# A change to a kernel

A Trainium2 kernel in raw Bass. Each change is traced through the code before it is run; then its result is given, and at the end why.

## The inputs

From the reference program:

~~~python
kernel_name = 'mk_seq_preln_d1_jaxref_r4_5c19c4'
~~~

The reference program's inputs, by name, type and shape:

~~~text
L0_attn_x: float32 [16, 512, 512]
L0_attn_Wq: float32 [256, 512]
L0_attn_Wk: float32 [256, 512]
L0_attn_Wv: float32 [512, 512]
L0_attn_Wog: float32 [512, 512]
L0_attn_Wig: float32 [8, 512]
L0_attn_big: float32 [8]
L0_attn_Wfg: float32 [8, 512]
L0_attn_bfg: float32 [8]
L0_attn_gamma: float32 [8, 64]
L0_attn_Wout: float32 [512, 512]
L0_ffn_w1: float32 [2048, 512]
L0_ffn_b1: float32 [2048]
L0_ffn_w2: float32 [512, 2048]
L0_ffn_b2: float32 [512]
~~~

## The kernel

This version passes the check below. Parts that the changes do not touch are left out, as marked.

~~~python
from contextlib import ExitStack
import concourse.bass as bass
from concourse import mybir
F32 = mybir.dt.float32
F16 = mybir.dt.float16
I32 = mybir.dt.int32
ALU = mybir.AluOpType
ACT = mybir.ActivationFunctionType
AX = mybir.AxisListType
RMAX = bass.bass_isa.ReduceOp.max
RADD = bass.bass_isa.ReduceOp.add
P = 128
CAP = 15.0
MLSTM_EPS = 1e-6
LN_EPS = 1e-5
# ... lines 16 to 22 stand in the diff
class Chain:
    def __init__(self, b, per):
        self.b, self.per, self.n = b, per, 0
    def next(self):
        self.n += 1
        assert self.n <= self.per, self.n
        return at(self.b, self.per, self.n)
DVE_L, DVE_A = 3, 6 + 4 + 4 * 5 + 4 + 2
POOL_A = 4
def block_program(nc, x, Wq, Wk, Wv, Wog, Wig, big, Wfg, bfg, gamma, Wout, w1, b1, w2, b2, out):
    B, S, D = x.shape
    QK, DV_ALL = Wq.shape[0], Wv.shape[0]
    NH, DHV = gamma.shape
    DQ = QK // NH
    FF = w1.shape[0]
    T = S // P
    KD = D // P
    NF = FF // P
    HG = NH * DQ // P
    H4 = NH // HG
    VA = DHV + 1
    GATE_F = 32
    GROWS = GATE_F + NH
    ROW_C, ROW_EM, ROW_G = range(3)
# ... lines 47 to 54 stand in the diff
    U_HT, U_Y, U_X = (14, 15, 16, 20), (17, 21, 24, 25), (18, 19, 22, 23)
    PA_USES = 26
    PS_USES = (1 + NH // 2, NH // 2)
# ... lines 58 to 61 left out
    gate_r = nc.dram_tensor("gate_r", (B, NH, S), F32, kind="Internal").ap()
    gate_w = nc.dram_tensor("gate_w", (B, NH, LATE), F32, kind="Internal").ap()
    with ExitStack() as ctx:
        def sb(name, shape, dt=F32):
            return ctx.enter_context(nc.sbuf_tensor(name, shape, dt))
        def pb(name):
            return ctx.enter_context(nc.psum_tensor(name, [P, 2, 512], F32))
        def sem(name):
            return ctx.enter_context(nc.semaphore(name))
        wT = sb("wT", [P, 2, KD, 4 * D], F16)
        wgT = sb("wgT", [P, 2, KD, GROWS], F16)
        w1T = sb("w1T", [P, KD, FF], F16)
        w2T = sb("w2T", [P, NF, D], F16)
        b1c = sb("b1c", [P, NF])
        b2r = sb("b2r", [P, D])
        gate_bias = sb("gate_bias", [GROWS, 1])
        ident = sb("ident", [P, P])
        ident16 = sb("ident16", [P, P], F16)
        causal = sb("causal", [P, P])
# ... lines 81 to 90 stand in the diff
        thr = sb("thr", [P, 4])
        xin = sb("xin", [P, T, D])
        xres = sb("xres", [P, T, D])
        x1b = sb("x1b", [P, T, D])
# ... lines 95 to 106 left out
        g32 = sb("g32", [P, 2, S])
# ... lines 108 to 116 left out
        th, ge = qT[0:GROWS, 0, :], qT[0:NH, 1, :]
# ... lines 118 to 123 left out
        def qst(b):
            return xres[:, :, :].bitcast(F16).rearrange("p t (a s) -> p (t a) s", s=S) if isinstance(b, int) and b == 0 \
                else gT[:, HI, NF - NH:NF, :]
# ... lines 127 to 140 stand in the diff
        s_wfree = [sem(f"s_wfree{n}") for n in range(4)]
        s_abs = sem("s_abs")
# ... lines 143 to 154 left out
        pa_free = [sem("pa_free0"), sem("pa_free1")]
# ... lines 156 to 184 left out
        def pa_done(b, use):
            return at(b, PA_USES // 2, (KD + use - skipped(b, use)) // 2 + 1)
        def x_use(b, k):
            return (b - 1, U_X[k]) if not (isinstance(b, int) and b == 0) else (-1, k + PA_USES - KD)
        def ps_done(b, n):
            return at(b, PS_USES[n % 2], PS_USES[n % 2] - NH // 2 + n // 2 + 1)
# ... lines 191 to 194 left out
        def tok(t):
            return slice(t * P, (t + 1) * P)
        def per_head(ap, n):
            return ap.rearrange("p (a h) -> p a h", h=H4).unsqueeze(3).to_broadcast([P, HG, H4, n])
        def heads(j):
# ... lines 200 to 208 stand in the diff
            return x2T[:, LO, u % 4, :]
        def pair_bank(q):
            return pf[:, q % 2, :].bitcast(F16).rearrange("p (u k c) -> p u k c", u=2, c=P)
        block = ctx.enter_context(nc.Block())
# ... lines 213 to 234 stand in the diff
                else:
                    sp.wait_ge(pf_fill, at(b - 1, PF_USES, U_T2 + KD))
                sp.dma_start(xres[:, :, :], x[b].rearrange("(t p) d -> p t d", p=P)).then_inc(res_loaded, 16)
            def gate_rows(b):
                sp.wait_ge(r_ok, at(b, 1, 1))
                sp.dma_start(gate_r[b], th[0:NH, :]).then_inc(r_stored, 16)
                sp.wait_ge(gate_act, at(b, 5, 4))
                sp.dma_start(gate_w[b], ge[:, 0:LATE]).then_inc(w_stored, 16)
                if not (isinstance(b, int) and b == 0):
                    sp.wait_ge(ph_fill, at(b, PH_USES, 0))
                sp.wait_ge(r_stored, at(b, 16, 16))
# ... lines 246 to 249 left out
                sp.wait_ge(w_stored, at(b, 16, 16))
                for h in range(H4):
                    for g in range(HG):
                        sp.dma_start(qw[h * DQ:(h + 1) * DQ, g, :],
                                     gate_w[b, g * H4 + h, :].partition_broadcast(DQ)).then_inc(w_loaded, 16)
            def next_x(b):
                sp.wait_ge(pa_fill, pa_filled(*x_use(b, KD - 1)))
                sp.dma_start(xin[:, :, :], x[b + 1].rearrange("(t p) d -> p t d", p=P)).then_inc(x_loaded, 16)
            def store(fb):
                for t in range(T):
                    use = U_F2 + t
                    sp.wait_ge(pf_free[use % 2], pf_done(fb, use))
                    sp.dma_start(out[fb, tok(t), :], x1b[:, t, :]).then_inc(out_stored[t], 16)
            next_x(0)
            gate_rows(0)
            for n in range(4):
                sp.wait_ge(s_tern, 4 * (n + 1))
                sp.dma_start(rows[:, 4 * n:4 * n + 4, :],
                             w2.rearrange("(n p) (c d) -> p n c d", p=P, d=D)[:, n, :, :]).then_inc(s_w12[1][n], 16)
# ... lines 269 to 278 left out
            for t in range(T):
                sp.wait_ge(out_stored[t], 16 * B)
        @block.gpsimd
        def _(pool):
            nc.gpsimd.memset(gate_bias[:, :], 0.0)
            nc.gpsimd.memset(th, 0.0).then_inc(s_const, 1)
            nc.gpsimd.memset(ident[:, :], 0.0)
            nc.gpsimd.memset(causal[:, :], 0.0)
# ... lines 287 to 293 stand in the diff
            nc.gpsimd.affine_select(out=ident[:, :], in_=ident[:, :], compare_op=ALU.not_equal, fill=1.0,
                                    base=0, pattern=[[-1, P]], channel_multiplier=1)
            nc.gpsimd.affine_select(out=causal[:, :], in_=causal[:, :], compare_op=ALU.is_ge, fill=MASKED,
                                    base=0, pattern=[[1, P]], channel_multiplier=-1)
            nc.gpsimd.affine_select(out=own_head[:, :], in_=own_head[:, :], compare_op=ALU.is_ge, fill=0.0,
                                    base=0, pattern=[[-DQ, H4]], channel_multiplier=1).then_inc(s_pchain, 1)
            pool.wait_ge(s_pchain, 2)
            nc.gpsimd.affine_select(out=own_head[:, :], in_=own_head[:, :], compare_op=ALU.is_ge, fill=0.0,
                                    base=DQ - 1, pattern=[[DQ, H4]], channel_multiplier=-1)
            nc.gpsimd.tensor_copy(ident16[:, :], ident[:, :]).then_inc(s_ident, 1)
            def w_sum(n):
                pool.wait_ge(s_asum, n + 1)
                nc.gpsimd.partition_all_reduce(thr[:, 1:2], thr[:, 0:1], P, RADD).then_inc(s_allsum, 1)
            def layer_norm(b):
                pool.wait_ge(var1, at(b, 1, 1))
                nc.gpsimd.tensor_tensor(rstd1[:, :], ve1[:, :], half[:, 0:T], ALU.pow).then_inc(rstd1_ok, 1)
            def ternary_low():
                for u in range(0, UNITS, 2):
# ... lines 312 to 315 left out
                    nc.gpsimd.tensor_scalar(low(u), rows[:, u, :], thr[:, 3:4], None, ALU.is_le).then_inc(s_low[0], 1)
            def decay(b):
                for n in range(NH // 2):
# ... lines 319 to 321 left out
                    nc.gpsimd.tensor_tensor(rows_of, rows_of,
                                            causal[:, :].unsqueeze(1).to_broadcast([P, 2 * T, P]),
                                            ALU.add).then_inc(masked, 1)
            def weigh_queries(b):
                pool.wait_ge(fcol_ok, at(b, 1, 1))
                pool.wait_ge(pa_free[(U_Q + 1) % 2], pa_done(b, U_Q + 1))
                pool.wait_ge(pa_free[U_Q % 2], pa_done(b, U_Q))
                nc.gpsimd.tensor_tensor(qw[:, :, :], qw[:, :, :], qT[:, :, P:S], ALU.mult).then_inc(qw_ok, 1)
            def head_norm(b, j):
                pool.wait_ge(hvar_ok, at(b, T, j + 1))
                nc.gpsimd.tensor_tensor(hinv[:, :], hvar[:, :], half[:, :], ALU.pow).then_inc(pool_a, 1)
                pool.wait_ge(pool_a, at(b, POOL_A, j + 1))
                hc = by_head(cent[j % 2])
                nc.gpsimd.tensor_tensor(hc, hc, per_head(hinv[:, :], DHV), ALU.mult).then_inc(hn_ok, 1)
            def gated_lo(b, j):
                pool.wait_ge(ho_hi, at(b, T, j + 1))
                nc.gpsimd.tensor_tensor(hoT[:, LO, :, tok(j)], hog[j % 2].rearrange("p (k s) -> p k s", s=P),
                                        hoT[:, HI, :, tok(j)], ALU.subtract).then_inc(ho_lo, 1)
            def residual_bias(b, t):
                use = U_Y[t]
                pool.wait_ge(pa_free[use % 2], pa_done(b, use))
                if not (isinstance(b, int) and b == 0):
                    pool.wait_ge(out_stored[t], at(b, 16, 0))
                nc.gpsimd.tensor_tensor(x1b[:, t, :], xres[:, t, :], b2r[:, :], ALU.add).then_inc(x1b_ok, 1)
            def layer_norm2(b):
# ... lines 347 to 354 stand in the diff
                first = isinstance(b, int) and b == 0
                decay(b)
                if first:
# ... lines 358 to 361 left out
                if first:
# ... lines 363 to 376 left out
            with pool.Fori(1, B - 1) as b:
                sequence(b, True)
# ... lines 379 to 399 stand in the diff
                for n in ns:
                    if n % 2 == 0:
                        act.wait_ge(s_w12[w][n // 2], 16)
                    if w == 0 and n == 0:
                        act.wait_ge(gate_act, 5)
                    else:
                        act.wait_ge(s_abs, UNITS // 2 * w + n)
                    if w == 1 and n == 0:
                        act.wait_ge(s_asum, 1)
                    nc.scalar.activation(g32[:, :, :], rows[:, 2 * n:2 * n + 2, :], ACT.Abs,
                                         accum_out=asum[:, n:n + 1]).then_inc(s_abs, 1)
            def ternary_out(w, pairs):
                for q in pairs:
                    act.wait_ge(s_ufill, UNITS // 2 * w + q + 1)
                    if w == 0:
                        dst = w1T[:, :, 2 * q * P:(2 * q + 2) * P].rearrange("p k (u c) -> p u k c", c=P)
                        src = pair_bank(q)
                    else:
                        dst = w2T[:, 8 * (q % 2):8 * (q % 2) + 8, q // 2 * P:(q // 2 + 1) * P]
                        src = pair_bank(q).rearrange("p u k c -> p (u k) c")
                    nc.scalar.activation(dst, src, ACT.Copy).then_inc(pf_free[q % 2], 1)
            def split_hi(b, ks):
                for k in ks:
                    when, use = x_use(b, k)
                    act.wait_ge(pa_fill, pa_filled(when, use))
# ... lines 425 to 430 stand in the diff
                act.wait_ge(gate_dve, at(b, 4, 1))
                nc.scalar.activation(ge, ge, ACT.Exp).then_inc(gate_act, 1)
# ... lines 433 to 445 stand in the diff
                act.wait_ge(pa_fill, pa_filled(b, use))
                nc.scalar.activation(vaug[:, t, :, 0:DHV], pa[:, use % 2, :].rearrange("p (h v) -> p h v", v=DHV),
                                     ACT.Copy, scale=evac[:, W_V:W_V + 1]).then_inc(pa_free[use % 2], 1)
            def output_gate(b, *ns):
                for n in ns:
                    use = U_O + n
                    act.wait_ge(pa_fill, pa_filled(b, use))
                    nc.scalar.activation(sigT[:, n, :], pa[:, use % 2, :], ACT.Copy,
                                         scale=evac[:, W_O:W_O + 1]).then_inc(pa_free[use % 2], 1)
            def sigmoids(b):
                for n in (U_O + 2, U_O + 3):
                    act.wait_ge(pa_free[n % 2], pa_done(b, n))
                nc.scalar.activation(sigT[:, :, :], sigT[:, :, :], ACT.Sigmoid).then_inc(sig_ok, 1)
            def gate_columns(b):
                act.wait_ge(ph_fill, at(b, PH_USES, U_GT + 1))
                nc.scalar.activation(gtok[:, :, :, :], ph[:, 0, :].rearrange("p (t a h) -> p t a h", t=T, h=32)[:, :, 0:3, 0:NH],
                                     ACT.Copy).then_inc(ph_free, 1)
            def keys(b, *ns):
                for n in ns:
                    use = U_K + n
                    act.wait_ge(pa_fill, pa_filled(b, use))
                    nc.scalar.activation(kT[:, n, :], pa[:, use % 2, :], ACT.Copy,
                                         scale=evac[:, W_QK:W_QK + 1]).then_inc(pa_free[use % 2], 1)
            def queries(b, *ns):
# ... lines 470 to 472 left out
                for n in ns:
                    use = U_Q + n
                    act.wait_ge(pa_fill, pa_filled(b, use))
                    nc.scalar.activation(qT[:, n, :], pa[:, use % 2, :], ACT.Copy,
                                         scale=evac[:, W_GELU:W_GELU + 1]).then_inc(pa_free[use % 2], 1)
# ... lines 478 to 486 left out
            def split2_hi(fb, ks):
                for k in ks:
                    act.wait_ge(pf_fill, at(fb, PF_USES, U_T2 + k + 1))
                    nc.scalar.activation(x2T[:, HI, k, :], pf[:, (U_T2 + k) % 2, :], ACT.Copy,
                                         scale=X_SCALE).then_inc(x2_hi, 1)
            def gelu(fb, f):
# ... lines 493 to 498 left out
                nc.scalar.activation(g32[:, f % 2, :], pf[:, use % 2, :], ACT.Gelu, bias=b1c[:, f:f + 1],
                                     scale=1.0 / X_SCALE).then_inc(pf_free[use % 2], 1)
                act.wait_ge(pf_free[use % 2], pf_done(fb, use))
                nc.scalar.activation(gT[:, HI, f, :], g32[:, f % 2, :], ACT.Copy,
                                     scale=wscale[:, W_GELU:W_GELU + 1]).then_inc(g_hi, 1)
            def squares(b, j):
                act.wait_ge(ph_free, at(b, PH_USES, U_H + j + 1))
                nc.scalar.activation(square, cent[j % 2].rearrange("p (a s) -> p a s", a=2), ACT.Square).then_inc(sq_ok, 1)
            def gated_hi(b, j):
                use = U_HT[j]
                act.wait_ge(pa_free[use % 2], pa_done(b, use))
                nc.scalar.activation(hoT[:, HI, :, tok(j)], hog[j % 2].rearrange("p (k s) -> p k s", s=P),
                                     ACT.Copy).then_inc(ho_hi, 1)
            def sequence(b, fb, ahead):
                gates(b)
                run_f = fb is not None
                if run_f:
                    keys(b, 0, 1)
# ... lines 517 to 532 stand in the diff
                output_gate(b, 1)
                if run_f:
# ... lines 535 to 537 left out
                if run_f:
# ... lines 539 to 541 left out
                if run_f:
# ... lines 543 to 567 left out
                gated_hi(b, 3)
                ternary2(6)
# ... lines 570 to 578 stand in the diff
            sequence(B - 1, B - 2, False)
            split2_hi(B - 1, range(KD))
            act.wait_ge(gs_ok, at(B - 1, NF, 0))
            for f in range(NF):
# ... lines 583 to 646 stand in the diff
                for u in units:
                    by_pool = w == 0 and u % 2 == 0
                    if not by_pool:
                        if u >= 4 or w > 0:
                            dve.wait_ge(s_tern, UNITS * w + u - 3)
                        nc.vector.tensor_scalar(low(u), rows[:, u, :], thr[:, 3:4], None, ALU.is_le).then_inc(s_low[1], 1)
# ... lines 653 to 655 left out
                    nc.vector.scalar_tensor_tensor(tern(u), rows[:, u, :], thr[:, 2:3], low(u), ALU.is_ge,
                                                   ALU.subtract).then_inc(s_tern, 1)
            def mean_var(st, mean, dif, dev, order, ch):
                nc.vector.tensor_tensor(mean[:, :], st[:, :, 1], st[:, :, 4], ALU.add)
                nc.vector.tensor_tensor(dif[:, :], st[:, :, 1], st[:, :, 4], ALU.subtract)
                nc.vector.tensor_tensor(dev[:, :], st[:, :, 2], st[:, :, 5], ALU.add).then_inc(order, 1)
                dve.wait_ge(order, ch.next())
                nc.vector.tensor_scalar(mean[:, :], mean[:, :], 0.5, None, ALU.mult)
                nc.vector.scalar_tensor_tensor(dif[:, :], dif[:, :], 0.25, dif[:, :], ALU.mult, ALU.mult)
                nc.vector.tensor_scalar(dev[:, :], dev[:, :], 1.0 / D, LN_EPS, ALU.mult, ALU.add).then_inc(order, 1)
                dve.wait_ge(order, ch.next())
# ... lines 667 to 680 left out
            def split_lo(b, ks):
                for k in ks:
                    when, use = x_use(b, k)
                    dve.wait_ge(x_hi, at(b, KD, k + 1))
                    nc.vector.scalar_tensor_tensor(xT[:, LO, k, :], pa[:, use % 2, :], X_SCALE, xT[:, HI, k, :],
                                                   ALU.mult, ALU.subtract).then_inc(pa_free[use % 2], 1)
            def gate_decay(b, ch, between):
                dve.wait_ge(pa_free[U_GATE % 2], pa_done(b, U_GATE))
                nc.vector.tensor_scalar(ge, th[GATE_F:GROWS, :], CAP, None, ALU.mult).then_inc(dve_a, 1)
                dve.wait_ge(dve_a, ch.next())
                nc.vector.scalar_tensor_tensor(ge, ge, -1.0, ge, ALU.mult, ALU.min).then_inc(gate_dve, 1)
                nc.vector.tensor_scalar(gi, th[0:NH, :], CAP, None, ALU.mult)
                nc.vector.tensor_scalar(gf, th[GATE_F:GROWS, :], CAP, 0.0, ALU.mult, ALU.min)
                between[0]()
                dve.wait_ge(gate_act, at(b, 5, 1))
                nc.vector.tensor_scalar(gu, ge, 1.0, None, ALU.add).then_inc(gate_dve, 1)
                dve.wait_ge(gate_dve, at(b, 4, 2))
                nc.vector.scalar_tensor_tensor(ge, gu, 1.0, ge, ALU.subtract, ALU.subtract).then_inc(dve_a, 1)
                dve.wait_ge(dve_a, ch.next())
                nc.vector.tensor_tensor(gf, gf, ge, ALU.add).then_inc(dve_a, 1)
                dve.wait_ge(dve_a, ch.next())
                dve.wait_ge(gate_act, at(b, 5, 2))
                nc.vector.tensor_tensor(gf, gf, gl, ALU.subtract).then_inc(dve_a, 1)
                dve.wait_ge(dve_a, ch.next())
                nc.vector.tensor_tensor_scan(gu, gf, gi, 0.0, ALU.add, ALU.max).then_inc(gate_dve, 1)
                for j in range(T):
                    last = nc.vector.tensor_tensor_scan(gl[:, tok(j)], one[0:NH, :].to_broadcast([NH, P]), gf[:, tok(j)], 0.0,
                                                        ALU.mult, ALU.add)
                last.then_inc(dve_a, 1)
                dve.wait_ge(dve_a, ch.next())
                nc.vector.tensor_tensor(th[0:NH, :], gl, gu, ALU.subtract).then_inc(r_ok, 1)
                nc.vector.tensor_tensor(stack[0:NH, :], gi, gl, ALU.subtract).then_inc(dve_a, 1)
                dve.wait_ge(dve_a, ch.next())
                dve.wait_ge(r_ok, at(b, 1, 1))
                chunks = (NH, T - 1, P)
                nc.vector.tensor_tensor(ge[:, 0:LATE].rearrange("h (c s) -> h c s", s=P),
                                        th[0:NH, P:S].rearrange("h (c s) -> h c s", s=P),
                                        gu[:, P - 1:LATE:P].unsqueeze(2).to_broadcast(list(chunks)), ALU.add)
                nc.vector.tensor_tensor(gf[:, 0:LATE].rearrange("h (c s) -> h c s", s=P),
                                        stack[0:NH, 0:LATE].rearrange("h (c s) -> h c s", s=P),
                                        th[0:NH, P - 1:LATE:P].unsqueeze(2).to_broadcast(list(chunks)),
                                        ALU.add).then_inc(gate_dve, 1)
                between[1]()
# ... lines 724 to 812 left out
            def residual(b, t, ch):
# ... lines 814 to 822 left out
                if t == T - 1:
                    mean_var(st2, mean2, dif2, dev2, dve_a, ch)
                    nc.vector.tensor_tensor(ve2[:, :], dif2[:, :], dev2[:, :], ALU.add).then_inc(var2, 1)
            def norm2_apply(fb, tiles):
                dve.wait_ge(rstd2_ok, at(fb, 1, 1))
                for t in tiles:
                    dve.wait_ge(x1b_ok, at(fb, T, t + 1))
                    nc.vector.tensor_scalar(xres[:, t, :], xres[:, t, :], mean2[:, t:t + 1], rstd2[:, t:t + 1],
                                            ALU.subtract, ALU.mult).then_inc(xn2_ok, 1)
            def split2_lo(fb, ks):
                for k in ks:
                    use = U_T2 + k
                    dve.wait_ge(x2_hi, at(fb, KD, k + 1))
                    nc.vector.scalar_tensor_tensor(x2T[:, LO, k, :], pf[:, use % 2, :], X_SCALE, x2T[:, HI, k, :],
                                                   ALU.mult, ALU.subtract).then_inc(pf_free[use % 2], 1)
            def gelu_lo(fb, f):
                dve.wait_ge(g_hi, at(fb, NF, f + 1))
                nc.vector.scalar_tensor_tensor(gT[:, LO, f, :], g32[:, f % 2, :], wscale[:, W_GELU:W_GELU + 1],
                                               gT[:, HI, f, :], ALU.mult, ALU.subtract).then_inc(gs_ok, 1)
            def result(fb, t):
# ... lines 843 to 845 left out
                nc.vector.scalar_tensor_tensor(x1b[:, t, :], pf[:, use % 2, :], winv[:, W_GELU:W_GELU + 1], x1b[:, t, :],
                                               ALU.mult, ALU.add).then_inc(pf_free[use % 2], 1)
# ... lines 848 to 858 stand in the diff
                    if h == 1:
                        keys_first(b)
                        chunk_decay(b)
                dve.wait_ge(k_ok, at(b, H4, H4))
                split_parts(b, ca, U_Q, qT[:, :, :])
                for h in range(H4):
                    if run_f and h % 2 == 0:
                        split2_lo(fb, (h, h + 1))
                    stack_heads(qst(b), (HI, LO, HI, LO), h, kq_ok)
# ... lines 868 to 910 left out
                if ahead:
                    split_lo(b + 1, (0, 1))
                gated(b, 3)
                ternary2(12, 13)
                residual(b, 1, ca)
                if ahead:
                    split_lo(b + 1, (2, 3))
                ternary2(14, 15)
                residual(b, 2, ca)
                done(3)
                residual(b, 3, ca)
# ... lines 922 to 934 stand in the diff
            sequence(B - 1, B - 2, False)
            norm2_apply(B - 1, range(T))
# ... lines 937 to 940 left out
                result(B - 1, t)
# ... lines 942 to 966 stand in the diff
                    pe.wait_ge(s_tern, 2 * n + 2)
# ... lines 968 to 973 left out
            def take_pa(b, use):
                count = pa_taken(b, use)
                if not (isinstance(count, int) and count == 0):
                    pe.wait_ge(pa_free[use % 2], count)
# ... lines 978 to 1015 left out
            def gate_columns(b):
                take_ph(b, U_GT)
                pe.wait_ge(gate_act, at(b, 5, 5))
                for t in range(T):
                    last = nc.tensor.transpose(ph[:, 0, t * P:t * P + STACK], stack[:, tok(t)],
                                               ident[0:STACK, 0:STACK])
                last.then_inc(ph_fill, 1)
# ... lines 1023 to 1101 left out
            def down(fb, t, fs):
                bank = take_pf(fb, U_F2 + t) if fs[0] == 0 else pf[:, (U_F2 + t) % 2, :]
                for f in fs:
                    if t == 0 and (f % 4 == 0 or f >= NF - 4):
                        pe.wait_ge(gs_ok, at(fb, NF, max(f + 1, min(f + 4, NF - 4))))
                    for part in (HI, LO):
                        last = nc.tensor.matmul(bank, gT[:, part, f, tok(t)], w2T[:, f, :],
                                                start=(f == 0 and part == HI), stop=(f == NF - 1 and part == LO))
# ... lines 1110 to 1113 left out
            def sequence(b, fb, ahead):
                def hidden(*fs):
                    if fb is not None:
                        for f in fs:
                            up(fb, f)
# ... lines 1119 to 1132 stand in the diff
                    if fb is not None and n in (1, 2):
                        transposes2(fb, (2 * n - 2, 2 * n - 1))
# ... lines 1135 to 1138 left out
                for n in range(NH):
                    if n != 1:
                        scores(b, max(n, 1))
                    if fb is None:
# ... lines 1143 to 1181 left out
                    transposes(b + 1, (3,))
                model(3, QUARTER[3])
# ... lines 1184 to 1191 stand in the diff
            sequence(B - 1, B - 2, False)
            transposes2(B - 1, range(KD))
# ... lines 1194 to 1197 left out
_INS = ["x", "Wq", "Wk", "Wv", "Wog", "Wig", "big", "Wfg", "bfg", "gamma", "Wout"]
_FFN = ["w1", "b1", "w2", "b2"]
# ... lines 1200 to 1213 left out
~~~

## The check

Each version is built for the chip and then run in the instruction-level simulator with its race detector on. The run must end, and the outputs must be finite and agree with the reference within bounds. A version can fail by a data race, a semaphore race, a deadlock, NaN or inf, wrong values, a read of memory that it has not written, or a refusal by the build. The simulator fills memory that was never written with NaN and refuses most reads of bytes that still belong to an earlier tile. The race detector takes semaphore waits and drains, with what follows from them, as order. Queue order serves between TensorE's matmuls and transposes, except in the row-tile case below; on another engine it does not order a compute instruction's write after an earlier compute instruction's read, whatever the distance. It also counts as data races, when nothing orders them, two engines on one PSUM bank and 32-partition quadrant, reads included; two matmuls from different row tiles of one tiling mode into one bank and quadrant; and two Pool instructions in which different Q7 cores both read or both write the same 16 partitions, the cores being counted from each operand's start partition. A wait on an engine's compute instruction covers its earlier compute instructions. Most reads of SBUF or PSUM bytes last written under another tensor's name are refused, padding included.

## Change 1, to the kernel above

~~~diff
--- before.py
+++ after.py
@@ -16,7 +16,8 @@
 MASKED = -30000.0
 X_SCALE = 2.0 ** 11
 H_SCALE = 2.0 ** 12
-TOP = 2.0 ** 14
+TOP = 2.0 ** 15
+TINY = 2.0 ** -100
 HI, LO = 0, 1
 def at(b, per, k):
     return b * per + k
@@ -47,8 +48,10 @@
     STACK = 2 * 32 + NH
     UNITS = FF * D // (P * D)
     LATE = S - P
-    C_QK, C_V, C_O, C_OUT = 0, D, 2 * D, 3 * D
-    W_QK, W_V, W_O, W_OUT, W_GATE, W_GELU = range(6)
+    G_V, G_QK, G_O, G_OUT = range(4)
+    C_V, C_QK, C_O, C_OUT = (g * D for g in range(4))
+    W_GATE, W_V, W_QK, W_O, W_OUT, W_GELU, GAMMA = range(7)
+    EARLY, LATER = slice(W_GATE, W_QK), slice(W_QK, GAMMA)
     assert (T, KD, HG, QK, DV_ALL) == (4, 4, 2, 256, D)
     HEADS = [g * H4 + h for h in range(H4) for g in range(HG)]
     U_GATE, U_V, U_K, U_Q, U_O, U_KLAST = 0, 1, 5, 7, 9, 13
@@ -81,10 +84,12 @@
         own_head = sb("own_head", [P, H4])
         one = sb("one", [P, 1])
         half = sb("half", [P, NH])
-        amax = sb("amax", [P, 6])
-        pow2 = sb("pow2", [P, 6])
+        peak = sb("peak", [P, 7])
+        bound = sb("bound", [P, 7])
+        floor2 = sb("floor2", [P, 6])
         wscale = sb("wscale", [P, 6])
         winv = sb("winv", [P, 6])
+        gcol = sb("gcol", [P, KD])
         split_scale = sb("split_scale", [P, 2])
         evac = sb("evac", [P, 6])
         asum = sb("asum", [P, UNITS // 2])
@@ -127,14 +132,17 @@
         rows = gT[:, :, :, :].bitcast(F32).rearrange("p a n s -> p (a n s)").rearrange("p (n s) -> p n s", s=D)
         pa, pf, ps, ph = pb("pa"), pb("pf"), pb("ps"), pb("ph")
         s_wload = [sem(f"s_wload{g}") for g in range(5)]
-        s_small = sem("s_small")
+        s_bias, s_small = sem("s_bias"), sem("s_small")
         s_w12 = [[sem(f"s_w{w}load{n}") for n in range(4)] for w in (1, 2)]
         s_const = sem("s_const")
         s_ident = sem("s_ident")
         s_pchain = sem("s_pchain")
         s_dchain = sem("s_dchain")
-        s_amax = sem("s_amax")
+        s_sums = sem("s_sums")
+        s_peak = sem("s_peak")
         s_allmax = sem("s_allmax")
+        s_bound = sem("s_bound")
+        s_rbound = sem("s_rbound")
         s_scales = sem("s_scales")
         s_whi = sem("s_whi")
         s_wfill = sem("s_wfill")
@@ -200,9 +208,12 @@
             return ph[:, :, 0:H4 * VA].rearrange("p a (h v) -> p a h v", v=VA)[:, :, :, 0:DHV]
         def by_head(ap):
             return ap.rearrange("p (a h v) -> p a h v", a=HG, h=H4)
-        wbank = [pa[:, 0, :], pa[:, 1, :], ps[:, 0, :], ps[:, 1, :]]
-        W_BANKS = 4 * KD + 1
-        W_READ = [(W_BANKS - n + 3) // 4 for n in range(4)]
+        wbank = [ps[:, 0, :], ps[:, 1, :], pf[:, 0, :], pf[:, 1, :]]
+        USES_V, USE_GATE, USES_QK, USES_O, USES_OUT = range(4), 4, range(5, 9), range(9, 13), range(13, 17)
+        def weight_use(n):
+            return (None, None) if n == USE_GATE else divmod(n - (n > USE_GATE), KD)
+        def w_read(n):
+            return n // 4 + 1
         def tern(u):
             return x2T[:, HI, u % 4, :]
         def low(u):
@@ -213,22 +224,23 @@
         @block.sync
         def _(sp):
             sp.dma_start(xin[:, :, :], x[0].rearrange("(t p) d -> p t d", p=P)).then_inc(x_loaded, 16)
-            for g, parts in enumerate(((Wq, Wk), (Wv,), (Wog,), (Wout,))):
+            for g, parts in enumerate(((Wv,), (Wq, Wk), (Wog,), (Wout,))):
                 n = 4 * g
                 for w in parts:
                     k = w.shape[0] // P
                     sp.dma_start(rows[:, n:n + k, :], w.rearrange("(n p) d -> p n d", p=P)).then_inc(s_wload[g], 16)
                     n += k
-                if g == 0:
+                if g == G_V:
                     sp.wait_ge(s_const, 1)
                     sp.dma_start(th[0:NH, :], Wig).then_inc(s_wload[4], 16)
                     sp.dma_start(th[GATE_F:GROWS, :], Wfg).then_inc(s_wload[4], 16)
-                    sp.dma_start(gate_bias[0:NH, :], big.unsqueeze(1)).then_inc(s_small, 16)
-                    sp.dma_start(gate_bias[GATE_F:GROWS, :], bfg.unsqueeze(1)).then_inc(s_small, 16)
-                    sp.dma_start(g32[:, 0, :], gamma.rearrange("h v -> (h v)").partition_broadcast(P)).then_inc(s_small, 16)
-                    sp.dma_start(b2r[:, :], b2.partition_broadcast(P)).then_inc(s_small, 16)
-                    sp.dma_start(b1c[:, :], b1.rearrange("(n p) -> p n", p=P),
-                                 allow_slow_non_contiguous=True).then_inc(s_small, 16)
+                    sp.dma_start(gate_bias[0:NH, :], big.unsqueeze(1)).then_inc(s_bias, 16)
+                    sp.dma_start(gate_bias[GATE_F:GROWS, :], bfg.unsqueeze(1)).then_inc(s_bias, 16)
+            sp.dma_start(gcol[:, :], gamma.rearrange("h v -> (h v)").rearrange("(k p) -> p k", p=P),
+                         allow_slow_non_contiguous=True).then_inc(s_small, 16)
+            sp.dma_start(b1c[:, :], b1.rearrange("(n p) -> p n", p=P),
+                         allow_slow_non_contiguous=True).then_inc(s_small, 16)
+            sp.dma_start(b2r[:, :], b2.partition_broadcast(P)).then_inc(s_small, 16)
             def stage_a(b):
                 if isinstance(b, int) and b == 0:
                     sp.wait_ge(ps_fill, sum(PS_USES))
@@ -287,7 +299,7 @@
             nc.gpsimd.memset(own_head[:, :], 1.0)
             nc.gpsimd.memset(one[:, :], 1.0)
             nc.gpsimd.memset(stack[:, :], 0.0)
-            nc.gpsimd.memset(amax[:, :], 0.0)
+            nc.gpsimd.memset(peak[:, :], 0.0)
             nc.gpsimd.memset(half[:, :], -0.5)
             nc.gpsimd.memset(vaug[:, :, :, DHV:VA], 1.0).then_inc(s_pchain, 1)
             pool.wait_ge(s_pchain, 1)
@@ -347,8 +359,18 @@
                 pool.wait_ge(var2, at(b, 1, 1))
                 nc.gpsimd.tensor_tensor(rstd2[:, :], ve2[:, :], half[:, 0:T], ALU.pow).then_inc(rstd2_ok, 1)
             layer_norm(0)
-            pool.wait_ge(s_amax, 1)
-            nc.gpsimd.partition_all_reduce(pow2[:, :], amax[:, :], P, RMAX).then_inc(s_allmax, 1)
+            def bounds(cols, sums, peaks, step):
+                pool.wait_ge(s_sums, sums)
+                if peaks:
+                    pool.wait_ge(s_peak, peaks)
+                n = cols.stop - cols.start
+                last = cols.stop + (cols == LATER)
+                nc.gpsimd.partition_all_reduce(bound[:, cols.start:last], peak[:, cols.start:last], P,
+                                               RMAX).then_inc(s_allmax, 1)
+                pool.wait_ge(s_bound, step)
+                nc.gpsimd.tensor_tensor(floor2[:, cols], bound[:, cols], half[:, 0:n], ALU.pow).then_inc(s_rbound, 1)
+            bounds(EARLY, 2, 0, 1)
+            bounds(LATER, 3, 1, 2)
             def sequence(b, ahead):
                 if ahead:
                     layer_norm(b + 1)
@@ -379,21 +401,34 @@
             sequence(B - 1, False)
         @block.scalar
         def _(act):
-            def weights_hi():
-                act.wait_ge(s_scales, 1)
-                for n in range(W_BANKS):
-                    g, k = divmod(n, KD)
+            def sum_squares(g):
+                if g is None:
+                    act.wait_ge(s_wload[4], 32)
+                    act.wait_ge(s_ident, 1)
+                    nc.scalar.activation(x1b[0:GROWS, 0, :], th, ACT.Square,
+                                         accum_out=peak[0:GROWS, W_GATE:W_GATE + 1]).then_inc(s_sums, 1)
+                else:
+                    act.wait_ge(s_wload[g], 32 if g == G_QK else 16)
+                    nc.scalar.activation(x1b[:, :, :], rows[:, 4 * g:4 * g + 4, :], ACT.Square,
+                                         accum_out=peak[:, W_V + g:W_V + g + 1]).then_inc(s_sums, 1)
+            def weights_hi(*uses):
+                for n in uses:
+                    g, k = weight_use(n)
                     act.wait_ge(s_wfill, n + 1)
-                    if g < 4:
-                        nc.scalar.activation(wT[:, HI, k, g * D:(g + 1) * D], wbank[n % 4], ACT.Copy,
-                                             scale=wscale[:, g:g + 1]).then_inc(s_whi, 1)
-                    else:
+                    if n in (USES_V[0], USES_QK[0]):
+                        act.wait_ge(s_scales, 1 if n == USES_V[0] else 2)
+                    if g is None:
                         nc.scalar.activation(wgT[:, HI, :, :], wbank[n % 4][:, 0:KD * GROWS].rearrange("p (k r) -> p k r", r=GROWS),
                                              ACT.Copy, scale=wscale[:, W_GATE:W_GATE + 1]).then_inc(s_whi, 1)
-            def load_w1():
-                for n in range(4):
-                    act.wait_ge(s_wfree[n], W_READ[n])
-                for n in range(4):
+                    else:
+                        scale = gcol[:, k:k + 1] if g == G_OUT else wscale[:, W_V + g:W_V + g + 1]
+                        nc.scalar.activation(wT[:, HI, k, g * D:(g + 1) * D], wbank[n % 4], ACT.Copy,
+                                             scale=scale).then_inc(s_whi, 1)
+            def load_w1(*quarters):
+                for n in quarters:
+                    act.wait_ge(s_wfill, (USES_V, USES_QK, USES_O, USES_OUT)[n][-1] + 1)
+                    if n in (G_O, G_OUT):
+                        act.wait_ge(s_peak, 1)
                     act.dma_start(rows[:, 4 * n:4 * n + 4, :],
                                   w1.rearrange("(n p) d -> p n d", p=P)[:, 4 * n:4 * n + 4, :]).then_inc(s_w12[0][n], 16)
             def absolute_sums(w, *ns):
@@ -425,6 +460,9 @@
                     nc.scalar.activation(xT[:, HI, k, :], pa[:, use % 2, :], ACT.Copy,
                                          scale=X_SCALE).then_inc(x_hi, 1)
             def gates(b):
+                def between(*uses):
+                    if isinstance(b, int) and b == 0:
+                        weights_hi(*uses)
                 act.wait_ge(pa_fill, pa_filled(b, U_GATE))
                 nc.scalar.activation(th, pa[0:GROWS, U_GATE % 2, :], ACT.Tanh, bias=gate_bias[:, 0:1],
                                      scale=evac[0:GROWS, W_GATE:W_GATE + 1]).then_inc(pa_free[U_GATE % 2], 1)
@@ -433,13 +471,16 @@
                 value(b, 0)
                 act.wait_ge(gate_dve, at(b, 4, 2))
                 nc.scalar.activation(gl, gu, ACT.Ln).then_inc(gate_act, 1)
+                between(*USES_QK[0:2])
                 value(b, 1)
+                between(USES_QK[2])
                 value(b, 2)
                 act.wait_ge(gate_dve, at(b, 4, 3))
                 nc.scalar.activation(stack[32:32 + NH, :], gu, ACT.Exp, scale=-1.0).then_inc(gate_act, 1)
                 act.wait_ge(gate_dve, at(b, 4, 4))
                 nc.scalar.activation(ge[:, 0:LATE], ge[:, 0:LATE], ACT.Exp).then_inc(gate_act, 1)
                 nc.scalar.activation(stack[64:64 + NH, 0:LATE], gf[:, 0:LATE], ACT.Exp).then_inc(gate_act, 1)
+                between(USES_QK[3])
                 value(b, 3)
             def value(b, t):
                 use = U_V + t
@@ -517,16 +558,21 @@
                     gate_columns(b)
                     queries(b, 0, 1)
                 else:
+                    load_w1(G_V, G_QK)
+                    weights_hi(*USES_O[0:2])
+                    keys(b, 0)
+                    weights_hi(*USES_O[2:4])
+                    keys(b, 1)
+                    load_w1(G_O)
+                    gate_columns(b)
                     absolute_sums(0, 0)
-                    keys(b, 0)
-                    absolute_sums(0, 1, 2)
-                    keys(b, 1)
-                    gate_columns(b)
-                    absolute_sums(0, 3, 4)
+                    weights_hi(*USES_OUT[0:2])
                     queries(b, 0)
-                    absolute_sums(0, 5)
+                    absolute_sums(0, 1)
+                    weights_hi(*USES_OUT[2:4])
+                    load_w1(G_OUT)
                     queries(b, 1)
-                    absolute_sums(0, 6, 7)
+                    absolute_sums(0, *range(2, 8))
                 decay(b, 0)
                 output_gate(b, 0)
                 decay(b, 2)
@@ -570,9 +616,12 @@
                 if ahead:
                     split_hi(b + 1, (2, 3))
                 ternary2(7)
+            sum_squares(G_V)
+            sum_squares(None)
+            sum_squares(G_QK)
             split_hi(0, range(KD))
-            weights_hi()
-            load_w1()
+            weights_hi(*USES_V)
+            weights_hi(USE_GATE)
             sequence(0, None, True)
             with act.Fori(1, B - 1) as b:
                 sequence(b, b - 1, True)
@@ -583,64 +632,70 @@
                 gelu(B - 1, f)
         @block.vector
         def _(dve):
-            def largest(g):
-                dve.wait_ge(s_wload[g], 32 if g == W_QK else 16)
-                if g == W_OUT:
-                    dve.wait_ge(s_small, 80)
-                    wo = rows[:, 4 * g:4 * g + 4, :]
-                    nc.vector.tensor_tensor(wo, wo, g32[:, 0, :].unsqueeze(1).to_broadcast([P, 4, D]),
-                                            ALU.mult).then_inc(s_dchain, 1)
-                    dve.wait_ge(s_dchain, 1)
-                if g == W_QK:
-                    dve.wait_ge(s_ident, 1)
-                nc.vector.tensor_reduce(amax[:, g:g + 1], rows[:, 4 * g:4 * g + 4, :], AX.XY, ALU.max,
-                                        apply_absolute_value=True)
-            def scales():
-                dve.wait_ge(s_wload[4], 32)
-                nc.vector.tensor_reduce(amax[0:GROWS, W_GATE:W_GATE + 1], th, AX.X, ALU.max, apply_absolute_value=True)
-                nc.vector.tensor_scalar(gate_bias[:, :], gate_bias[:, :], 1.0 / CAP, None, ALU.mult)
-                nc.vector.tensor_reduce(amax[:, W_GELU:W_GELU + 1], b1c[:, :], AX.X, ALU.max,
-                                        apply_absolute_value=True).then_inc(s_amax, 1)
-                dve.wait_ge(s_allmax, 1)
-                nc.vector.tensor_scalar(pow2[:, W_GELU:W_GELU + 1], pow2[:, W_GELU:W_GELU + 1], float(D), None,
-                                        ALU.add).then_inc(s_dchain, 1)
-                dve.wait_ge(s_dchain, 2)
-                bits = pow2[:, :].bitcast(I32)
-                nc.vector.tensor_scalar(bits, bits, 0x7F800000, None, ALU.bitwise_and).then_inc(s_dchain, 1)
-                dve.wait_ge(s_dchain, 3)
-                nc.vector.tensor_scalar(pow2[:, :], pow2[:, :], 2.0 ** -100, 1.0 / TOP, ALU.max, ALU.mult).then_inc(s_dchain, 1)
-                dve.wait_ge(s_dchain, 4)
-                nc.vector.reciprocal(wscale[:, :], pow2[:, :])
-                nc.vector.tensor_copy(winv[:, :], pow2[:, :])
-                nc.vector.tensor_scalar(split_scale[:, 1:2], pow2[:, W_QK:W_QK + 1], 2.0 ** 9, pow2[:, W_QK:W_QK + 1],
-                                        ALU.mult, ALU.mult)
-                for g, c in ((W_QK, 1.0 / X_SCALE), (W_V, 1.0 / X_SCALE), (W_O, 1.0 / X_SCALE), (W_OUT, 1.0 / H_SCALE),
-                             (W_GATE, 1.0 / (X_SCALE * CAP))):
-                    nc.vector.tensor_scalar(evac[:, g:g + 1], pow2[:, g:g + 1], c, None, ALU.mult)
-                nc.vector.tensor_scalar(evac[:, W_GELU:W_GELU + 1], pow2[:, W_QK:W_QK + 1], DQ ** -0.5 / X_SCALE, None,
-                                        ALU.mult).then_inc(s_scales, 1)
-                dve.wait_ge(s_scales, 1)
-                nc.vector.tensor_scalar(split_scale[:, 0:1], wscale[:, W_QK:W_QK + 1], 2.0 ** -9, None, ALU.mult)
-                nc.vector.tensor_scalar(split_scale[:, 1:2], split_scale[:, 1:2], 2.0 ** 9, None,
-                                        ALU.mult).then_inc(s_dchain, 1)
-            def weights_lo():
-                for n in range(W_BANKS):
-                    g, k = divmod(n, KD)
+            ch_setup = Chain(0, 99)
+            def setup_step(ins):
+                ins.then_inc(s_dchain, 1)
+                dve.wait_ge(s_dchain, ch_setup.next())
+            def largest():
+                dve.wait_ge(s_ident, 1)
+                for g in (G_O, G_OUT):
+                    dve.wait_ge(s_wload[g], 16)
+                    nc.vector.tensor_reduce(peak[:, W_V + g:W_V + g + 1], rows[:, 4 * g:4 * g + 4, :], AX.XY, ALU.max,
+                                            apply_absolute_value=True)
+                dve.wait_ge(s_small, 48)
+                nc.vector.tensor_reduce(peak[:, GAMMA:GAMMA + 1], gcol[:, :], AX.X, ALU.max, apply_absolute_value=True)
+                nc.vector.tensor_reduce(peak[:, W_GELU:W_GELU + 1], b1c[:, :], AX.X, ALU.max,
+                                        apply_absolute_value=True).then_inc(s_peak, 1)
+            def bounds(cols, step):
+                dve.wait_ge(s_allmax, step)
+                if step == 2:
+                    gelu, wout, gmax = (bound[:, c:c + 1] for c in (W_GELU, W_OUT, GAMMA))
+                    setup_step(nc.vector.tensor_scalar(gelu, gelu, float(D), None, ALU.add))
+                    magnitudes = bound[:, W_O:GAMMA]
+                    setup_step(nc.vector.scalar_tensor_tensor(magnitudes, magnitudes, 1.0, magnitudes, ALU.mult, ALU.mult))
+                    setup_step(nc.vector.tensor_scalar(wout, wout, gmax, gmax, ALU.mult, ALU.mult))
+                nc.vector.tensor_scalar(bound[:, cols], bound[:, cols], TINY, None, ALU.max).then_inc(s_bound, 1)
+            def scales(cols, step):
+                dve.wait_ge(s_rbound, step)
+                bits = floor2[:, cols].bitcast(I32)
+                setup_step(nc.vector.tensor_scalar(bits, bits, 0x7F800000, None, ALU.bitwise_and))
+                setup_step(nc.vector.tensor_scalar(wscale[:, cols], floor2[:, cols], TOP, None, ALU.mult))
+                setup_step(nc.vector.reciprocal(winv[:, cols], wscale[:, cols]))
+                if step == 1:
+                    dve.wait_ge(s_bias, 32)
+                    nc.vector.tensor_scalar(gate_bias[:, :], gate_bias[:, :], 1.0 / CAP, None, ALU.mult)
+                    nc.vector.tensor_scalar(evac[:, W_V:W_V + 1], winv[:, W_V:W_V + 1], 1.0 / X_SCALE, None, ALU.mult)
+                    nc.vector.tensor_scalar(evac[:, W_GATE:W_GATE + 1], winv[:, W_GATE:W_GATE + 1], 1.0 / (X_SCALE * CAP), None,
+                                            ALU.mult).then_inc(s_scales, 1)
+                else:
+                    qk = winv[:, W_QK:W_QK + 1]
+                    nc.vector.tensor_scalar(evac[:, W_QK:W_QK + 1], qk, 1.0 / X_SCALE, None, ALU.mult)
+                    nc.vector.tensor_scalar(evac[:, W_GELU:W_GELU + 1], qk, DQ ** -0.5 / X_SCALE, None, ALU.mult)
+                    nc.vector.tensor_scalar(evac[:, W_O:W_O + 1], winv[:, W_O:W_O + 1], 1.0 / X_SCALE, None, ALU.mult)
+                    nc.vector.tensor_scalar(evac[:, W_OUT:W_OUT + 1], winv[:, W_OUT:W_OUT + 1], 1.0 / H_SCALE, None, ALU.mult)
+                    nc.vector.tensor_scalar(split_scale[:, 0:1], wscale[:, W_QK:W_QK + 1], 2.0 ** -5, None, ALU.mult)
+                    nc.vector.tensor_scalar(split_scale[:, 1:2], qk, 2.0 ** 10, qk, ALU.mult, ALU.mult)
+                    nc.vector.tensor_scalar(gcol[:, :], gcol[:, :], wscale[:, W_OUT:W_OUT + 1], None, ALU.mult).then_inc(s_scales, 1)
+                dve.wait_ge(s_scales, step)
+            def weights_lo(*uses):
+                for n in uses:
+                    g, k = weight_use(n)
                     dve.wait_ge(s_whi, n + 1)
-                    if g < 4:
+                    if g is None:
+                        hi, lo = (wgT[:, part, :, :] for part in (HI, LO))
+                        src = wbank[n % 4][:, 0:KD * GROWS].rearrange("p (k r) -> p k r", r=GROWS)
+                        scale = wscale[:, W_GATE:W_GATE + 1]
+                    else:
                         hi, lo = (wT[:, part, k, g * D:(g + 1) * D] for part in (HI, LO))
                         src = wbank[n % 4]
-                    else:
-                        hi, lo = (wgT[:, part, :, :] for part in (HI, LO))
-                        src = wbank[n % 4][:, 0:KD * GROWS].rearrange("p (k r) -> p k r", r=GROWS)
-                    nc.vector.scalar_tensor_tensor(lo, src, wscale[:, g:g + 1], hi, ALU.mult,
-                                                   ALU.subtract).then_inc(s_wfree[n % 4], 1)
+                        scale = gcol[:, k:k + 1] if g == G_OUT else wscale[:, W_V + g:W_V + g + 1]
+                    nc.vector.scalar_tensor_tensor(lo, src, scale, hi, ALU.mult, ALU.subtract).then_inc(s_wfree[n % 4], 1)
             def threshold(w):
                 dve.wait_ge(s_abs, UNITS // 2 * (w + 1))
                 nc.vector.tensor_reduce(thr[:, 0:1], asum[:, :], AX.X, ALU.add).then_inc(s_asum, 1)
                 dve.wait_ge(s_allsum, w + 1)
                 nc.vector.tensor_scalar(thr[:, 2:3], thr[:, 1:2], 1.0 / (FF * D), 0.7, ALU.mult, ALU.mult).then_inc(s_dchain, 1)
-                dve.wait_ge(s_dchain, 6 + w)
+                dve.wait_ge(s_dchain, ch_setup.next())
                 nc.vector.tensor_scalar(thr[:, 3:4], thr[:, 2:3], -1.0, None, ALU.mult).then_inc(s_thr, 1)
                 dve.wait_ge(s_thr, w + 1)
             def ternary(w, units):
@@ -848,11 +903,15 @@
             def sequence(b, fb, ahead):
                 ca = Chain(b, DVE_A)
                 run_f = fb is not None
-                gate_decay(b, ca, [lambda: norm2_apply(fb, (0, 1)) if run_f else None,
-                                   lambda: norm2_apply(fb, (2, 3)) if run_f else None])
+                gate_decay(b, ca, [lambda: norm2_apply(fb, (0, 1)) if run_f else weights_lo(*USES_QK[0:2]),
+                                   lambda: norm2_apply(fb, (2, 3)) if run_f else weights_lo(*USES_QK[2:4])])
+                if not run_f:
+                    weights_lo(*USES_O)
                 if ahead:
                     norm_stats(b + 1)
                     norm_apply(b + 1)
+                if not run_f:
+                    weights_lo(*USES_OUT)
                 split_parts(b, ca, U_K, kT[:, :, :])
                 for h in range(H4):
                     stack_heads(kst, (HI, HI, LO, LO), h, k_ok)
@@ -922,13 +981,15 @@
                 assert ca.n == DVE_A, ca.n
             norm_stats(0)
             norm_apply(0)
-            largest(W_QK)
-            split_lo(0, range(KD))
-            largest(W_V)
-            largest(W_O)
-            largest(W_OUT)
-            scales()
-            weights_lo()
+            bounds(EARLY, 1)
+            split_lo(0, (0, 1))
+            scales(EARLY, 1)
+            split_lo(0, (2, 3))
+            weights_lo(*USES_V)
+            weights_lo(USE_GATE)
+            largest()
+            bounds(LATER, 2)
+            scales(LATER, 2)
             sequence(0, None, True)
             with dve.Fori(1, B - 1) as b:
                 sequence(b, b - 1, True)
@@ -942,25 +1003,28 @@
         @block.tensor
         def _(pe):
             PARTS = ((HI, HI), (HI, LO), (LO, HI))
-            def weights():
-                pe.wait_ge(s_ident, 1)
-                pe.wait_ge(s_amax, 1)
-                for n in range(2):
-                    pe.wait_ge(pa_free[n], pa_done(*x_use(0, 2 + n)))
-                for n in range(W_BANKS):
-                    g, k = divmod(n, KD)
+            def weights(*uses):
+                for n in uses:
+                    g, k = weight_use(n)
                     bank = wbank[n % 4]
+                    if n == 0:
+                        pe.wait_ge(s_ident, 1)
+                    if g is None:
+                        pe.wait_ge(s_wload[4], 32)
+                    elif k == 0:
+                        pe.wait_ge(s_wload[g], 32 if g == G_QK else 16)
                     if n >= 4:
                         pe.wait_ge(s_wfree[n % 4], n // 4)
                     for i in range(4):
-                        if g < 4:
+                        if g is not None:
                             last = nc.tensor.transpose(bank[:, tok(i)], rows[:, 4 * g + i, tok(k)], ident[:, :])
                         else:
                             last = nc.tensor.transpose(bank[:, i * GROWS:(i + 1) * GROWS], th[:, tok(i)],
                                                        ident[0:GROWS, 0:GROWS])
                     last.then_inc(s_wfill, 1)
-                for n in range(4):
-                    pe.wait_ge(s_wfree[n], W_READ[n])
+            def weights_ready(*uses):
+                for n in uses:
+                    pe.wait_ge(s_wfree[n % 4], w_read(n))
             def ternary_transpose(w, pairs):
                 for q in pairs:
                     n = UNITS // 2 * w + q
@@ -1119,14 +1183,31 @@
                 def model(t, fs):
                     if fb is not None:
                         down(fb, t, fs)
+                first = fb is None
+                def prepare(*uses):
+                    if first:
+                        weights(*uses)
+                if first:
+                    weights_ready(USE_GATE)
                 gates(b)
+                prepare(*USES_QK[0:2])
+                if first:
+                    weights_ready(*USES_V)
                 for t in range(T):
                     tokens(b, U_V + t, xT, t, C_V)
+                    prepare(*USES_QK[t + 2:t + 3])
+                prepare(*USES_O[0:2])
+                if first:
+                    weights_ready(*USES_QK)
                 for n in range(HG):
                     features(b, U_K + n, C_QK + QK + n * P)
+                    prepare(USES_O[n + 2])
                 gate_columns(b)
                 for n in range(HG):
                     features(b, U_Q + n, C_QK + n * P)
+                    prepare(*USES_OUT[2 * n:2 * n + 2])
+                if first:
+                    weights_ready(*USES_O, *USES_OUT)
                 key_tokens_first(b)
                 for n in range(KD):
                     features(b, U_O + n, C_O + n * P)
@@ -1184,8 +1265,9 @@
                 project(b, 2)
                 ternary2(7)
                 project(b, 3)
+            weights(*USES_V)
             transposes(0, range(KD))
-            weights()
+            weights(USE_GATE)
             sequence(0, None, True)
             with pe.Fori(1, B - 1) as b:
                 sequence(b, b - 1, True)
~~~

### Trace

1. The hunks in diff order.
- Constants: TOP doubles and TINY is added.
- Groups are renumbered to V, QK, O, OUT, with new column order and slices EARLY (0:2) and LATER (2:6).
- `amax`/`pow2` become `peak`, `bound` [P,7] and `floor2`; `gcol` [P,4] is new.
- Semaphores: `s_bias`, `s_sums`, `s_peak`, `s_bound` and `s_rbound` are new.
- `wbank` moves from pa/ps to ps/pf, with 17 numbered uses.
- SP: Wv loads first, the gate biases count on `s_bias`, and gamma goes to `gcol`.
- Pool: `memset(peak)`, plus two `bounds` steps.
- ACT: `sum_squares` writes `x1b` scratch and `peak` columns; `weights_hi` and `load_w1` are spread through the first sequence.
- DVE: `largest`, `bounds`, `scales` and `weights_lo` are spread likewise.
- PE: `weights` is spread, and `weights_ready` is added.

2. Bank counting. Use n sits in bank n%4, so V is 0,1,2,3, the gate is 0, and QK is 1,2,3,0. PE waits `s_wfree[n % 4], n // 4`: use 4 needs bank 0 at 1 (use 0); use 5 needs bank 1 at 1 (use 1); use 9 needs bank 1 at 2 (uses 1 and 5); use 16 needs bank 0 at 4 (uses 0, 4, 8, 12). `w_read(n)` = n//4+1 is the count after use n. The numbers agree, and the first `scores` on ps follow `weights_ready(*USES_O, *USES_OUT)`.

3. Scales. `floor2` is the masked inverse root of the bound, so `wscale` is a power of two, and `winv` is its reciprocal. `setup_step` puts a `s_dchain` wait between each dependent DVE pair. Pool's `pow` on `floor2` [P,2] or [P,4] reads `half` [P,NH], which has been filled. GpSimd touches no PSUM here. `last = cols.stop + (cols == LATER)` gives 7 for LATER and 2 for EARLY, inside [P,7]. No illegal operand appears.

4. Who writes `peak` first? Pool runs `nc.gpsimd.memset(peak[:, :], 0.0)`, covering all seven columns. Its completion reaches other engines through `s_pchain`, which Pool itself waits on, and then through `s_ident`. Pool's earlier `s_const` increment sits on `memset(th, 0.0)`, before the `peak` memset, so it does not cover it.

5. What does ACT wait on before it writes `peak`? The first call is `sum_squares(G_V)`. G_V = 0, so it takes the else branch: `act.wait_ge(s_wload[g], 32 if g == G_QK else 16)`, which is `s_wload[0]` at 16. It then writes `accum_out=peak[:, W_V + g:W_V + g + 1]`, column 1. `s_wload[0]` is raised by the Wv DMA, which SP issues ahead of `sp.wait_ge(s_const, 1)`; that DMA follows only SP's own x load, and nothing in it depends on Pool.

6. Could an earlier ACT wait cover it? The main ACT body begins with `sum_squares(G_V)` immediately after the function definitions. `act.wait_ge(s_ident, 1)` stands only in the `g is None` branch, the second call, so it comes after the write to column 1. The removed DVE code had `if g == W_QK: dve.wait_ge(s_ident, 1)` on its first trip; the new first writer has no equivalent. The memset and the accumulator write therefore share 128 partitions of column 1, on two engines with no order either way. By the Trainium skill's architecture overview, engines run independently and synchronise only by semaphores. This is a data race. On a late memset, the V sum would also be zeroed.

7. The `x1b` scratch: `sum_squares(None)` and `sum_squares(G_QK)` write over `x1b` with no `s_sums` wait between, whereas `absolute_sums` waits on its own `s_abs` count before rewriting `g32`. This is a second possible race, a write after a write on one engine; step 6 does not need it.

8. `th`: ACT's Square reads it and `gates` later overwrites it. The Tanh waits `pa_fill`, after PE's `weights_ready(USE_GATE)`, which follows DVE's `weights_lo(USE_GATE)`, ACT's `s_whi`, `s_scales`, `s_allmax` and `s_sums` 2. That chain closes the read-then-write.

9. The set-up chain of waits: DVE's `bounds(EARLY, 1)` waits `s_allmax` 1, which Pool raises after `s_sums` 2. ACT supplies those two before `split_hi`, depending only on DMA and Pool. DVE's `s_bound` then lets Pool raise `s_rbound`, and `scales` finishes. No cycle here.

10. The first sequence: does DVE's `between[0]` meet ACT's order? On DVE in `gate_decay`, `gate_dve` reaches 1, then `between[0]()` runs `weights_lo(*USES_QK[0:2])`, with n = 5 first, waiting `s_whi` >= 6. By then ACT has done V (4) and the gate (1), so `s_whi` is 5. DVE's second `gate_dve` increment, on `gu`, comes after `between[0]()`. On ACT, `gates` does the Exp, `value(b, 0)`, then `act.wait_ge(gate_dve, at(b, 4, 2))`, then Ln, and only then `between(*USES_QK[0:2])`, which would raise `s_whi` to 6.

11. So ACT waits for `gate_dve` = 2 while DVE holds at `s_whi` >= 6. Those are the only increments of each that can come. The two stop for ever in the first sequence, on any schedule: a deadlock as well.

12. Order of the findings. The unordered `peak` pair executes at the very start, when Wv has landed, long before the gates of sequence 0. The race detector has both accesses in hand before the run can stall at step 10. The race holds on every schedule because no semaphore links the pair. The forecast is a failure by data race on `peak`, with the ACT/DVE deadlock behind it; the deadlock would be the report only if races were told after the run's end.

Verdict before the run: it fails with a data race (chance of passing: 2 in 100).

### Result

The version failed with a data race.

~~~text
RaceCondition: Single-core race (core 0)
WRITE(peak) without proper synchronization with prior op WRITE(peak) which is Pool instruction #12, but this WRITE is only synchronized with Pool instructions through #4.
Prior Instruction I-270 :  PL Memset out=[dt.float32@peak_set:[[7, 128], [1, 7]]] mode=Const constant=0 
Current Instruction I-498 : ACT Activation wait:S[s_wload0]>=16 out=[dt.float32@x1b_set:[[2048, 128], [1, 2048]], dt.float32@peak_set+1:[[7, 128], [1, 1]]] in=[dt.float32@gT_set:[[8192, 128], [1, 2048]], 0, 1, 0] func=ActivationFunctionType.Square  update:S[s_sums]++1
~~~

## Trying a fix

Steps 4 to 6 found this: I-270, Pool #12, is the `peak` memset, and I-498 is `sum_squares(G_V)`. ACT must wait `s_ident` before every call. Step 7's `x1b` rewrites need `s_sums` waits, and the deadlock of steps 10 and 11 needs uses 5 and 6 before `gate_dve` 2.

~~~diff
--- before.py
+++ after.py
@@ -403,11 +403,14 @@
         def _(act):
             def sum_squares(g):
+                act.wait_ge(s_ident, 1)
                 if g is None:
                     act.wait_ge(s_wload[4], 32)
-                    act.wait_ge(s_ident, 1)
+                    act.wait_ge(s_sums, 1)
                     nc.scalar.activation(x1b[0:GROWS, 0, :], th, ACT.Square,
                                          accum_out=peak[0:GROWS, W_GATE:W_GATE + 1]).then_inc(s_sums, 1)
                 else:
                     act.wait_ge(s_wload[g], 32 if g == G_QK else 16)
+                    if g == G_QK:
+                        act.wait_ge(s_sums, 2)
                     nc.scalar.activation(x1b[:, :, :], rows[:, 4 * g:4 * g + 4, :], ACT.Square,
                                          accum_out=peak[:, W_V + g:W_V + g + 1]).then_inc(s_sums, 1)
@@ -470,7 +473,7 @@
                 nc.scalar.activation(ge, ge, ACT.Exp).then_inc(gate_act, 1)
                 value(b, 0)
+                between(*USES_QK[0:2])
                 act.wait_ge(gate_dve, at(b, 4, 2))
                 nc.scalar.activation(gl, gu, ACT.Ln).then_inc(gate_act, 1)
-                between(*USES_QK[0:2])
                 value(b, 1)
                 between(USES_QK[2])
~~~

`s_ident` follows the `peak` memset and needs nothing of ACT. The `s_sums` waits order the three `x1b` writes. PE fills uses 5 and 6 right after `gates`, with banks 1 and 2 free, and `s_scales` 2 precedes DVE's sequence, so ACT can raise `s_whi` to 7 before it waits for `gate_dve` 2. Later waits for uses 7 to 16 close in order. Left-out aliases and the new rounding remain the risk. Chance of passing: 77 in 100.

The patched version passed the check.

The pass confirms the three edits, in two hunks, together; none was tested alone, and no chip ran them. The `s_ident` wait before `sum_squares(G_V)` cures the race. "ACT must wait `s_ident` before every call" is too strong: one wait before `sum_squares(G_V)` suffices, and `s_pchain` at 1 would too. That first Square now also waits for the identity tiles, and Ln for uses 5 and 6. "needs" overstates too: `weights_lo` could have moved instead to break the deadlock, and whether the `x1b` rewrites need their waits was not tested.

## Why change 1 failed

The check's rule decides: a wait on an engine's compute instruction covers its earlier compute instructions, and a wait in a later call covers nothing before it. Before the change, `dve.wait_ge(s_ident, 1)` guarded the first writer of `amax`; and all weight uses were finished before the first sequence, so none stood inside the gate handshake between ACT and DVE.

A chip could meet the race too, and lose the V sum: the Trainium skill's architecture page calls unsynchronised access a real hazard. How often the memset comes late was not measured.

The trace in hindsight. Step 1 says too much of DVE: `largest`, `bounds` and `scales` all run before `sequence(0, None, True)`, and only `weights_lo` reaches into the first sequence. Steps 4 to 6 decided it, and the result settles that pair.

The deadlock of steps 10 and 11 recounts correctly but was not run. The patched version lacks it, since ACT handles uses 5 and 6 before it waits for `gate_dve` 2, and PE fills them without waiting for either engine's later gate work; PE's `gates` body is left out, so for that part this rests on the pass.

The `x1b` doubt of step 7 stays unsettled: the failing run stopped earlier, and the patched version adds `s_sums` waits at 1 and 2, so neither run tests the lines without them. Step 2's remark on `scores` touches a body that is left out.

To carry over. When a change moves the first write of a cleared buffer to another engine or an earlier call, check that a wait at or before this very call covers the clearing memset. Check too that work interleaved into two engines' handshakes does not wait on something that the other engine raises only after a wait which this engine satisfies later.
